# A change to a kernel

A Trainium2 kernel in raw Bass. Each change is traced through the code before it is run; then its result is given, and at the end why.

## The inputs

From the reference program:

~~~python
kernel_name = 'mk_conv_preact_d4_conv_nchw256_r4_29c0bb'
~~~

The reference program's inputs, by name, type and shape:

~~~text
x: float32 [16, 64, 16, 16]
L0_conv_od1_ca: float32 [16, 64]
L0_conv_od1_fs: float32 [64, 16]
L0_conv_od1_fc: float32 [64, 16]
L0_conv_od1_ff: float32 [64, 16]
L0_conv_od1_fw: float32 [64, 16]
L0_conv_od1_sp: float32 [1, 64, 3, 3]
L0_conv_od1_W: float32 [64, 64]
L0_conv_bn1_g: float32 [64]
L0_conv_bn1_b: float32 [64]
L0_conv_bn1_m: float32 [64]
L0_conv_bn1_v: float32 [64]
L0_conv_od2_ca: float32 [16, 64]
L0_conv_od2_fs: float32 [64, 16]
L0_conv_od2_fc: float32 [64, 16]
L0_conv_od2_ff: float32 [128, 16]
L0_conv_od2_fw: float32 [128, 16]
L0_conv_od2_sp: float32 [1, 64, 3, 3]
L0_conv_od2_W: float32 [128, 64]
L0_conv_bn2_g: float32 [128]
L0_conv_bn2_b: float32 [128]
L0_conv_bn2_m: float32 [128]
L0_conv_bn2_v: float32 [128]
L0_conv_proj_w: float32 [64, 128]
L0_conv_bn3_g: float32 [64]
L0_conv_bn3_b: float32 [64]
L0_conv_bn3_m: float32 [64]
L0_conv_bn3_v: float32 [64]
L0_conv_ca_w1: float32 [4, 64]
L0_conv_ca_w2: float32 [64, 4]
L0_conv_sa_w: float32 [1, 2, 7, 7]
L1_conv_Wk: float32 [64, 64]
L1_conv_bk: float32 [64]
L1_conv_Wq: float32 [64, 64]
L1_conv_bq: float32 [64]
L1_conv_Wv: float32 [64, 64]
L1_conv_bv: float32 [64]
L1_conv_Wr: float32 [64, 64]
L1_conv_br: float32 [64]
L1_conv_w_dw: float32 [64, 2]
L2_conv_W3: float32 [64, 64, 3, 3]
L2_conv_W1: float32 [64, 64]
L2_conv_b: float32 [64, 8]
L3_conv_w_qk: float32 [128, 64]
L3_conv_qk_g: float32 [128]
L3_conv_qk_b: float32 [128]
L3_conv_qk_m: float32 [128]
L3_conv_qk_v: float32 [128]
L3_conv_w_v: float32 [64, 64]
L3_conv_v_g: float32 [64]
L3_conv_v_b: float32 [64]
L3_conv_v_m: float32 [64]
L3_conv_v_v: float32 [64]
L3_conv_w_pe: float32 [64, 1, 5, 5]
L3_conv_pe_g: float32 [64]
L3_conv_pe_b: float32 [64]
L3_conv_pe_m: float32 [64]
L3_conv_pe_v: float32 [64]
L3_conv_w_proj: float32 [64, 64]
L3_conv_pr_g: float32 [64]
L3_conv_pr_b: float32 [64]
L3_conv_pr_m: float32 [64]
L3_conv_pr_v: float32 [64]
~~~

## The kernel

This version passes the check below. Parts that the changes do not touch are left out, as marked.

~~~python
from contextlib import ExitStack
import numpy as np
import concourse.bass as bass
from concourse import mybir
P = 128
C = 64
NB = 16
NP = NB // 2
W = 16
HW = W * W
CH = NP // 2
NG = NP // 2
GB = 2 * NG
NK = HW // P
HEADS = 8
HD = C // HEADS
AREA = 4
AP_ = HW // AREA
NT = NP * AREA
MASKED = -1e30
# ... lines 21 to 27 stand in the diff
          ("Wk", 128), ("Wq", 128), ("Wv", 128), ("Wr", 128), ("bv_row", 128), ("bq_row", 128), ("w0_row", 128),
          ("w1_row", 128),
          ("W3", 9 * 128), ("Wc", 128),
          ("qW", 128), ("kW", 128), ("vW", 128), ("pW", 128)]
BN1, BN2, BN3, BNQ, BNK, BNV, BNPE, BNPR = range(8)
PE_HALF = 8
NBN = 10
PARAM = [("g", NBN), ("b", NBN), ("m", NBN), ("v", NBN), ("bk", 1), ("br", 1), ("w0", 1), ("hb", 8), ("pe", 25), ("pe4", 10)]
def places(table):
    at, out = 0, {}
    for name, n in table:
        out[name] = (at, at + n)
# ... lines 40 to 50 stand in the diff
         + [(n, 1) for n in ("ctx", "gate", "taps", "conv", "sum", "spread")]
         + [("y2", 0), ("y3", 0), ("y2", 1), ("y3", 1), ("mlp1",), ("mlp2",), ("h4T", 0), ("h4T", 1), ("conv7",),
            ("add", 0), ("add", 1)]
         + [("norm", 1), ("in1", 0), ("in1", 1), ("pyramid",), ("levels", 0), ("levels", 1), ("levels_T", 0),
            ("levels_T", 1), ("scores1", 0), ("scores1", 1), ("mix", 0), ("mix", 1), ("out1", 0), ("out1", 1)]
         + [("norm", 2), ("het", 0), ("het", 1)])
# ... lines 57 to 76 left out
def program(nc, x_in, const_in, shift_in, weight_in, param_in, out):
# ... lines 78 to 81 left out
    X_AXIS = mybir.AxisListType.X
# ... lines 83 to 87 left out
    with ExitStack() as ctx:
        def sb(name, cols, dt=F32):
            return ctx.enter_context(nc.sbuf_tensor(name, [P, cols], dt))[:, :]
# ... lines 91 to 93 left out
        def bank(n, a=0, b=512):
            return psum[:, n * 512 + a:n * 512 + b]
        X = sb("X", NP * HW).rearrange("p (t n) -> p t n", t=NP)
# ... lines 97 to 100 left out
        def cst(name):
            return const[:, const_at[name][0]:const_at[name][1]]
# ... lines 103 to 106 left out
        ident = cst("ident")
# ... lines 108 to 111 left out
        v_pad = sb("v_pad", NP * 400).rearrange("p (t y x) -> p t y x", t=NP, y=20)
        w4 = sb("w4", 2 * 5 * 32).rearrange("p (h x o) -> p h x o", h=2, x=5)
        small_bytes = [0]
        small = sb("small", 1200)
# ... lines 116 to 119 left out
        bn_s, bn_t, bn_ve = sm(NBN), sm(NBN), sm(NBN)
# ... lines 121 to 130 left out
        mlp_s, cag = sm(NP), sm(NP)
        sT = sm(2 * NK * NB).rearrange("p (c k i) -> p c k i", c=2, k=NK)
        kmax, kbias, ksum, krec = sm(NP), sm(NP), sm(NP), sm(NP)
        lmax, lbias = ([sm(NP) for _ in range(3)] for _ in range(2))
        lsum, lrec = (sm(3 * NP).rearrange("p (t s) -> p t s", t=NP) for _ in range(2))
        pe_w, pe4_w = sm(25), sm(10)
# ... lines 137 to 143 stand in the diff
        def take(cols):
            used[0] += cols
            assert used[0] <= AREA_COLS, used[0]
            return region[:, used[0] - cols:used[0]]
# ... lines 148 to 180 left out
        e_lT = [tokens_of_pairs() for _ in range(3)]
        att = pairs(384, "p (t s c) -> p t s c", s=3)
        ctxT = pairs(128)
        mix, mix2 = e_l[0], e_l[1]
# ... lines 185 to 199 stand in the diff
        v_twice = take(8 * 2 * AP_).rearrange("p (t r m) -> p t r m", t=8, r=2)
        x_loaded = [sem(f"x_loaded{j}") for j in range(CH)]
        pairavg_loaded, const_loaded, param_loaded, w_early, w_late, shift_loaded = (
            sem(n) for n in ("pairavg_loaded", "const_loaded", "param_loaded", "w_early", "w_late", "shift_loaded"))
        stored = [sem(f"stored{r}") for r in range(4)]
        v4_ready = [sem(f"v4_ready{r}") for r in range(2)]
        names = ("half_ready bn_ve_ready bn_pow_ready bias_ready bn_ready row_ready zero_ready zero3_ready diag_ready pe4_ready hetw_ready "
                 "xmean_ready y1_mm h1_ready y2_mm h2_ready y3_mm h3_ready max_ready mean_ready mlp1_mm mlp1_ready "
                 "mlp2_mm cag_ready h4_ready h4T_mm sT_part sT_ready conv7_mm map3_ready map3_mm  "
                 "k_mm  kbias_ready ek_ready ekT_mm ekT_ready xT_mm xT_ready vT_mm vT_ready qT_mm ql_ready "
# ... lines 210 to 216 stand in the diff
        (half_ready, bn_ve_ready, bn_pow_ready, bias_ready, bn_ready, row_ready, zero_ready, zero3_ready, diag_ready, pe4_ready, hetw_ready,
         xmean_ready, y1_mm, h1_ready, y2_mm, h2_ready, y3_mm, h3_ready, max_ready, mean_ready, mlp1_mm, mlp1_ready,
         mlp2_mm, cag_ready, h4_ready, h4T_mm, sT_part, sT_ready, conv7_mm, map3_ready, map3_mm,
         k_mm, kbias_ready, ek_ready, ekT_mm, ekT_ready, xT_mm, xT_ready, vT_mm, vT_ready, qT_mm, ql_ready,
# ... lines 221 to 227 stand in the diff
         map_mm, xs_ready) = ([sem(f"{n}{i + 1}") for i in range(2)] for n in (
             "ctx_mm", "ctx_ready", "gate_mm", "gate_ready", "dyn_ready", "taps_mm", "split_ready", "conv_mm",
             "conv_ready", "sum_mm", "map_ready", "map_mm", "xs_ready"))
        lbias_ready, el_ready, elT_mm, elT_ready = ([sem(f"{n}_{g}") for g in range(2)] for n in (
            "lbias_ready", "el_ready", "elT_mm", "elT_ready"))
        x_ready = [sem(f"x{l}_ready") for l in range(1, 4)]
        gn_mv, gn_avg, gn_var, gn_pow, gn_coef, xn_ready = (
            [sem(f"{n}_{g}") for g in range(2)] for n in ("gn_mv", "gn_avg", "gn_var", "gn_pow", "gn_coef", "xn_ready"))
        ring = {"bulk": [0, 1, 2, 3, 4, 5], "small": [6, 7]}
        claimed = {"bulk": 0, "small": 0}
        reader = {}
        where = {}
        def claim(pe, key, sem_of_reader, value, kind="bulk"):
            n = ring[kind][claimed[kind] % len(ring[kind])]
            claimed[kind] += 1
            if n in reader:
                pe.wait_ge(*reader[n])
            reader[n] = (sem_of_reader, value)
            where[key] = n
            return n
        block = ctx.enter_context(nc.Block())
        @block.tensor
        def _(pe):
            mm, tr = nc.tensor.matmul, nc.tensor.transpose
# ... lines 252 to 259 left out
            def context(i, g):
                _, _, ctx_src, ca, _, _ = conv_in[i]
# ... lines 262 to 269 left out
            def gates(i, g):
                _, ctx_, _, _, gates_w, n_gates = conv_in[i]
# ... lines 272 to 277 left out
            def tap_sums(i, g):
                src = conv_in[i][0]
# ... lines 280 to 288 left out
            def shift_taps(i, g):
# ... lines 290 to 294 left out
                for k in range(NK):
                    for tap in range(9):
                        dy, dx = tap // 3, tap % 3
# ... lines 298 to 451 left out
            def context_out(t):
# ... lines 453 to 455 left out
                mm(bank(n, 0, 128), ctxT[:, t, :], wr_s, start=True, stop=True).then_inc(cw_mm, 1)
# ... lines 457 to 464 left out
            def out_product(t):
# ... lines 466 to 468 left out
                mm(bank(n, 0, HW), mix2[:, t, 0:128], q1[:, t, :], start=True, stop=True).then_inc(y1out_mm, 1)
# ... lines 470 to 486 left out
            def out1(jj, g):
                for t in (4 * g + 2 * jj, 4 * g + 2 * jj + 1):
                    out_product(t)
            def het(jj, g):
                j = 2 * g + jj
                pe.wait_ge(hetw_ready, 1)
                pe.wait_ge(xn_ready[g], 2 * NG + 2 * jj + 2)
                n = claim(pe, ("het", j), x_ready[2], 2 * j + 2)
                for tap in range(9):
                    dy, dx = tap // 3, tap % 3
# ... lines 497 to 507 stand in the diff
                mm(bank(n), wt(w), xn3[:, 2 * j:2 * j + 2, :].rearrange("p t n -> p (t n)"), start=True, stop=True)\
                    .then_inc(mm_sem, 1)
            def block3_v(t, kind):
                pe.wait_ge(v3_ready, t // 2 + 1)
                pe.wait_ge(twice_ready, 2 * (t + 1))
                n = claim(pe, ("va", t), va_ready, 2 * t + 2, kind)
                for a in range(AREA):
                    last = tr(bank(n, a * 128, (a + 1) * 128), v_twice[:, (4 * t + a) % 8, :, :].rearrange("p r m -> p (r m)"),
                              ident)
                last.then_inc(va_mm, 1)
# ... lines 518 to 524 stand in the diff
                              v4[:, j % 2, c, :, :, dx:dx + W], start=(dx == 0), stop=(dx == 4),
# ... lines 526 to 568 stand in the diff
                n = claim(pe, ("y3out", t), yout_ready, t + 1, "M")
                mm(bank(n, 0, HW), wt("pW"), opp[:, t % 2, :], start=True, stop=True).then_inc(y3out_mm, 1)
            def start3():
                for which in "kqv":
                    block3_in(0, which)
            steps = {"norm": group_means, "ctx": context, "gate": gates, "taps": tap_sums, "conv": shift_taps,
                     "sum": sum_parts, "spread": spread, "y1": y1, "y2": y2, "y3": y3, "mlp1": channel_mlp1,
                     "mlp2": channel_mlp2, "h4T": tokens4, "conv7": conv7, "add": add0, "in1": in1, "pyramid": pyramid,
                     "levels": levels1, "levels_T": levels_T, "scores1": scores1, "mix": mix1, "out1": out1, "het": het,
                     "start3": start3}
            for name, *at in SCHEDULE:
                if name in steps:
# ... lines 581 to 610 stand in the diff
            small_n = [0]
            stats_at = {}
# ... lines 613 to 620 left out
            def gn_stats(l, t, src_sem, value):
                dve.wait_ge(src_sem, value)
                v.bn_stats(stats[l][:, t, :], X[:, t, :]).then_inc(dve_small, 1)
# ... lines 624 to 629 left out
            def gn_variance(l, g):
# ... lines 631 to 637 left out
                v.scalar_tensor_tensor(out=gn_ve[l][:, c], in0=gn_d2[l][:, c], scalar=GN_EPS, in1=avg[:, :, 1],
                                       op0=ALU.add, op1=ALU.add).then_inc(gn_var[g], 1)
            def gn_coefs(l, g):
# ... lines 641 to 644 left out
                v.scalar_tensor_tensor(out=gn_nb[l][:, c], in0=avg[:, :, 0], scalar=-1.0, in1=gn_rs[l][:, c],
                                       op0=ALU.mult, op1=ALU.mult).then_inc(gn_coef[g], 1)
            def gn_apply(l, t, dst):
                dve.wait_ge(gn_coef[t // NG], l + 1)
                src = X[:, t, :]
                if len(dst.shape) == 3:
                    src = src.rearrange("p (y x) -> p y x", y=W)
                v.tensor_scalar(dst, src, gn_rs[l][:, t:t + 1], gn_nb[l][:, t:t + 1], ALU.mult, ALU.add)\
                    .then_inc(xn_ready[t // NG], 1)
            dve.wait_ge(param_loaded, 16)
            v.tensor_scalar(bn_ve, par("v"), 1e-5, None, ALU.add).then_inc(bn_ve_ready, 1)
# ... lines 656 to 733 left out
                step(v.tensor_tensor(W3, W3, cst("het").unsqueeze(1).broadcast_to([P, 9, 128]), ALU.mult))
                step(v.tensor_scalar(cst("het"), cst("het"), -1.0, 1.0, ALU.mult, ALU.add))
# ... lines 736 to 822 left out
                v.tensor_tensor(ctxT[:, t, :], bank(n, 384, 512), cst("own"), ALU.mult).then_inc(ctxT_ready, 1)
# ... lines 824 to 829 left out
            def mixing(j):
# ... lines 831 to 849 left out
                for t in ts:
                    dve.wait_ge(cw_mm, t + 1)
                    dve.wait_ge(dve_small, at[t])
                    v.scalar_tensor_tensor(out=mix2[:, t, 0:128], in0=bank(where[("cw", t)], 0, 128),
                                           scalar=krec[:, t:t + 1], in1=mix[:, t, 0:128],
                                           op0=ALU.mult, op1=ALU.add).then_inc(mix_ready, 1)
            def add_out1(t):
                dve.wait_ge(y1out_mm, t + 1)
                v.scalar_tensor_tensor(out=X[:, t, :], in0=bank(where[("y1out", t)], 0, HW), scalar=w0br,
                                       in1=X[:, t, :], op0=ALU.add, op1=ALU.add).then_inc(x_ready[1], 1)
# ... lines 860 to 876 left out
            def out1(jj, g):
# ... lines 878 to 882 left out
            def het(jj, g):
                j = 2 * g + jj
                dve.wait_ge(het_mm, j + 1)
                n = where[("het", j)]
                for q in range(2):
                    t = 2 * j + q
                    v.scalar_tensor_tensor(out=X[:, t, :], in0=bank(n, q * HW, (q + 1) * HW), scalar=hb_sum,
                                           in1=X[:, t, :], op0=ALU.add, op1=ALU.add).then_inc(x_ready[2], 1)
                for t in (2 * j, 2 * j + 1):
# ... lines 892 to 959 stand in the diff
                                       in1=acc[:, t % 4, :], op0=ALU.add, op1=ALU.add).then_inc(opp_ready, 1)
            def add_out3(t):
                dve.wait_ge(y3out_mm, t + 1)
                dve.wait_ge(xt_ready, t + 1)
                if t >= 4:
                    dve.wait_ge(stored[t % 4], 16 * (t // 4))
# ... lines 966 to 1009 stand in the diff
            def gates(i, g):
                act.wait_ge(gate_mm[i], g + 1)
# ... lines 1012 to 1023 left out
            def silu1(g):
                act.wait_ge(dyn_ready[0], 3 * (g + 1))
                for t in range(NG * g, NG * (g + 1)):
                    act.wait_ge(y1_mm, t // 2 + 1)
                    q = t % 2
                    a.activation(h1[:, t, :], bank(where[("y1", t // 2)], q * HW, (q + 1) * HW), ACT.Silu,
                                 scale=sa1[:, 0, t:t + 1], bias=bn_t[:, BN1:BN1 + 1], accum_out=hsum1[:, t:t + 1])\
                        .then_inc(h1_ready, 1)
            def silu2(jj, g):
                act.wait_ge(dyn_ready[1], 3 * (g + 1))
                for t in (4 * g + 2 * jj, 4 * g + 2 * jj + 1):
                    for b in range(2):
                        act.wait_ge(y2_mm, 2 * t + b + 1)
                        a.activation(h2[:, t, b, :], bank(where[("y2", t, b)], 0, HW), ACT.Silu,
                                     scale=sa2[:, b, t:t + 1], bias=bn_t[:, BN2:BN2 + 1]).then_inc(h2_ready, 1)
            def silu3(jj, g):
                for t in (4 * g + 2 * jj, 4 * g + 2 * jj + 1):
                    act.wait_ge(y3_mm, t + 1)
                    a.activation(h3[:, t, :], bank(where[("y3", t)], 0, HW), ACT.Silu, scale=bn_s[:, BN3:BN3 + 1],
                                 bias=bn_t[:, BN3:BN3 + 1], accum_out=hsum3[:, t:t + 1]).then_inc(h3_ready, 1)
# ... lines 1044 to 1051 left out
            def exp_keys(j):
                act.wait_ge(kbias_ready, j + 1)
                for q in range(2):
                    t = 2 * j + q
                    a.activation(ek[:, t, :], bank(where[("k", j)], q * HW, (q + 1) * HW), ACT.Exp,
                                 bias=kbias[:, t:t + 1], accum_out=ksum[:, t:t + 1]).then_inc(ek_ready, 1)
            def copy_T(key, mm_sem, step, j, dst, ready):
                act.wait_ge(mm_sem, step + 1)
                a.activation(dst[:, :, 2 * j:2 * j + 2, :].rearrange("p k t c -> p t k c"),
                             bank(where[(*key, step)]).rearrange("p (t k c) -> p t k c", t=2, k=NK), ACT.Copy)\
                    .then_inc(ready, 1)
            def exp_level(j, s):
# ... lines 1064 to 1066 left out
                for q in range(2):
                    t = 2 * j + q
                    if s == 0:
                        src = xn1[:, t, :]
                    else:
                        src = bank(where[("l", j * 2 + s - 1)], q * HW, (q + 1) * HW)
                    a.activation(e_l[s][:, t, :], src, ACT.Exp, bias=lbias[s][:, t:t + 1],
                                 accum_out=lsum[:, t, s:s + 1]).then_inc(el_ready[j // 2], 1)
            def pyramid_out(g):
                for s in (1, 2):
                    for jn in range(NK):
                        step = (g * 2 + s - 1) * NK + jn
                        act.wait_ge(lT_mm, step + 1)
                        a.activation(lT[s][:, jn, 4 * g:4 * g + 4, :], bank(where[("lT", step)]).rearrange("p (t c) -> p t c", t=4),
                                     ACT.Copy).then_inc(lT_ready, 1)
# ... lines 1082 to 1089 left out
            def channel_softmax(t):
                act.wait_ge(arec_ready, t + 1)
                for s in range(3):
                    last = a.activation(att[:, t, s, :], att[:, t, s, :], ACT.Exp, scale=lrec[:, t, s:s + 1],
                                        bias=abias[:, t, s:s + 1], accum_out=asum[:, t, s:s + 1])
# ... lines 1095 to 1113 left out
            def scores1(jj, g):
                j = 2 * g + jj
                queries_out(j)
                channel_softmax(2 * j)
# ... lines 1118 to 1133 stand in the diff
                a.activation(v_pad[:, 2 * j:2 * j + 2, 2:18, 2:18],
                             bank(where[("v3", j)]).rearrange("p (t y x) -> p t y x", t=2, y=W), ACT.Identity,
                             scale=bn_s[:, BNV:BNV + 1], bias=bn_t[:, BNV:BNV + 1]).then_inc(v3_ready, 1)
            def masked_keys(j, h):
# ... lines 1138 to 1145 stand in the diff
                    act.wait_ge(e3T_mm, u - NE + 1)
                a.activation(e3[:, u % NE, :], s_sub[:, u % NE, :], ACT.Exp, scale=HD ** -0.5).then_inc(e3_ready, 1)
            def probs_out(u):
                act.wait_ge(e3T_mm, u + 1)
# ... lines 1150 to 1163 stand in the diff
                     "levels": levels1, "levels_T": levels_T, "scores1": scores1, "start3": start3}
# ... lines 1165 to 1187 stand in the diff
            g_.memset(half_neg, -0.5).then_inc(half_ready, 1)
            def gn_power(l, g):
                pool.wait_ge(gn_var[g], l + 1)
                c = slice(4 * g, 4 * g + 4)
                g_.tensor_tensor(gn_rs[l][:, c], gn_ve[l][:, c], half_neg[:, 0:4], ALU.pow).then_inc(gn_pow[g], 1)
# ... lines 1193 to 1195 left out
            g_.tensor_tensor(bn_ve, bn_ve, half_neg, ALU.pow).then_inc(bn_pow_ready, 1)
            gn_power(0, 1)
            g_.memset(xn_pad.rearrange("p t y x -> p (t y x)"), 0.0).then_inc(zero_ready, 1)
            g_.memset(v_pad.rearrange("p t y x -> p (t y x)"), 0.0).then_inc(zero3_ready, 1)
            pool.wait_ge(bn_ready, 1)
            g_.tensor_scalar(pe_w, par("pe"), bn_s[:, BNPE:BNPE + 1], None, ALU.mult).then_inc(diag_ready, 1)
            pool.wait_ge(diag_ready, 1)
            pool.wait_ge(const_loaded, 16)
            for h in range(2):
                c = slice(5 * h, 5 * h + 5)
                g_.tensor_scalar(pe4_w[:, c], par("pe4")[:, c], bn_s[:, PE_HALF + h:PE_HALF + h + 1], None, ALU.mult)\
                    .then_inc(pe4_ready, 1)
                pool.wait_ge(pe4_ready, h + 1)
                g_.tensor_tensor(w4[:, h, :, :], cst("eye4").unsqueeze(1).broadcast_to([P, 5, 32]),
                                 pe4_w[:, c].unsqueeze(2).broadcast_to([P, 5, 32]), ALU.mult).then_inc(diag_ready, 1)
            for name, *at in SCHEDULE:
# ... lines 1212 to 1230 stand in the diff
                for t in (2 * j, 2 * j + 1):
                    at = 4 * (t % 2)
                    for r in range(2):
# ... lines 1234 to 1239 stand in the diff
                sp.dma_start(X[:, 2 * j:2 * j + 2, :], x_dram[:, 2 * j:2 * j + 2, :]).then_inc(x_loaded[j], 16)
            load_x(0)
# ... lines 1242 to 1252 left out
            def shifted_values(j):
                sp.wait_ge(v3_ready, j + 1)
                if j >= 2:
                    sp.wait_ge(pe_mm, j - 1)
                for c in range(4):
                    for s in range(PE_ROWS):
                        sp.dma_start(v4[32 * s:32 * s + 32, j % 2, c, :, :, :],
                                     v_pad[32 * c:32 * c + 32, 2 * j:2 * j + 2, s:s + W, :]).then_inc(v4_ready[j % 2], 16)
            sp.wait_ge(x_ready[1], NP)
# ... lines 1262 to 1268 left out
            for r in range(4):
                sp.wait_ge(stored[r], 16 * NP // 4)
# ... lines 1271 to 1277 left out
    at, n = places(table)
# ... lines 1279 to 1284 left out
def constants():
    i = np.arange(P)
    same_group = (i[:, None] // 2 == i[None] // 2) * 0.5
    own = (i[:, None] // C == i[None] // C) * 1.0
    y, x = np.divmod(np.arange(HW), W)
    def blur(ksize, sigma):
# ... lines 1291 to 1295 left out
        dy, dx = y[:, None] - y[None] + r, x[:, None] - x[None] + r
# ... lines 1297 to 1300 left out
    def chunks(m):
        return m.reshape(NK, P, -1).transpose(1, 0, 2).reshape(P, -1)
    het = ((i[:, None] % C) // (C // 8) - i[None] % C) % 2 == 0
    spread = np.zeros((GB, NG, P))
    for t in range(NG):
        for b in range(2):
            spread[2 * t + b, t, b * C:(b + 1) * C] = 1.0
# ... lines 1308 to 1314 stand in the diff
    return const, chunks(pad.reshape(HW, -1) * BF16_ONE).astype(np.uint16)
def layout(i):
    def col(a):
        return np.tile(np.asarray(a).reshape(-1, 1), (P // np.asarray(a).size, 1))
    def row(a):
        return np.broadcast_to(np.tile(np.asarray(a), 2), (P, P))
# ... lines 1321 to 1351 left out
        return np.concatenate([col(a) for a in cols + [pe[:32], pe[32:]]], 1)
    pe4 = i["L3_conv_w_pe"].reshape(2, 32, 5, 5)[:, :, :PE_ROWS].transpose(2, 1, 0, 3).reshape(P, 10)
    param = pack(PARAM, {
        **{k: norms(k) for k in "gbmv"}, "bk": col(i["L1_conv_bk"]), "br": col(i["L1_conv_br"]),
        "w0": col(i["L1_conv_w_dw"][:, 0]), "hb": np.tile(i["L2_conv_b"], (2, 1)),
        "pe": np.tile(i["L3_conv_w_pe"].reshape(C, 25), (2, 1)),
# ... lines 1358 to 1374 left out
~~~

## The check

Each version is built for the chip and then run in the instruction-level simulator with its race detector on. The run must end, and the outputs must be finite and agree with the reference within bounds. A version can fail by a data race, a semaphore race, a deadlock, NaN or inf, wrong values, a read of memory that it has not written, or a refusal by the build. The simulator fills memory that was never written with NaN and refuses most reads of bytes that still belong to an earlier tile.

## Change 1, to the kernel above

~~~diff
--- before.py
+++ after.py
@@ -21,7 +21,7 @@
 BF16_ONE = 0x3F80
 GN_EPS = 1e-5
 CONST = [("pairavg", 128), ("ident", 128), ("own", 128), ("apart", 128), ("fold", 64), ("lap1", 2 * HW),
-         ("lap2", 2 * HW), ("headmask", HEADS), ("het", 128), ("spread", NG * 128), ("sumparts", GB), ("eye4", 32)]
+         ("lap2", 2 * HW), ("headmask", 4), ("het", 128), ("spread", NG * 128), ("sumparts", GB), ("eye4", 32)]
 WEIGHT = [("ca1", 32), ("gates1", 4 * 128), ("sp1", 18), ("W1", 128),
           ("ca2", 32), ("gates2", 6 * 128), ("sp2", 18), ("W2", 128), ("proj", 64), ("caw1", 8), ("caw2", 128),
           ("K7", NK * 2 * HW),
@@ -40,11 +40,10 @@
         at += n
     return out, at
 PE_ROWS = 4
-KM_ACT = 5
-KM_DVE = HEADS - KM_ACT
-STEPS_MORE = 9
-DVE_TAPS = [(dy, dx) for dy in range(PE_ROWS, 5) for dx in range(5)]
-ND = len(DVE_TAPS)
+HG = 4
+STEPS_MORE = 12
+POOL_TAPS = [(dy, dx) for dy in range(PE_ROWS, 5) for dx in range(5)]
+ND = len(POOL_TAPS)
 def level_step(jj, s):
     return jj if s == 0 else 2 + 2 * jj + s - 1
 CHAIN = ([("norm", 0)] + [(n, 0) for n in ("ctx", "gate", "taps", "conv", "sum", "spread")] + [("y1",)]
@@ -137,7 +136,7 @@
         amax, abias, asum, arec = (sm(3 * NP).rearrange("p (t s) -> p t s", t=NP) for _ in range(4))
         qmax, qsum, qrec = (sm(NP * NK * 2) for _ in range(3))
         smax = sb("smax", NT * HEADS).rearrange("p (t h) -> p t h", t=NT)
-        orec = sb("orec", NT * HEADS).rearrange("p (t h) -> p t h", t=NT)
+        orec = sb("orec", NT * HEADS).rearrange("p (t g h) -> p t g h", t=NP, g=4)
         AREA_COLS = 33300
         region = sb("region", AREA_COLS)
         used = [0]
@@ -185,15 +184,14 @@
         wr_s = sb("wr_s", 128)
         used[0] = 0
         xn3 = take(NP * HW).rearrange("p (t n) -> p t n", t=NP)
-        qb = take(NT * 128).rearrange("p (t b n) -> p t b n", t=NT, b=2)
-        k3 = take(2 * 512).rearrange("p (s n) -> p s n", s=2)
-        km = take(2 * 8 * 512).rearrange("p (s t h m) -> p s t h m", s=2, t=8, h=HEADS)
+        q3, k3 = (take(2 * 512).rearrange("p (s t m) -> p s t m", s=2, t=8) for _ in range(2))
+        km = take(2 * 4 * 512).rearrange("p (s t h m) -> p s t h m", s=2, t=8, h=HG)
         va = take(NT * 144).rearrange("p (t b h e) -> p t b h e", t=NT, b=2, h=HEADS, e=9)
         NE = 4
         s_sub = take(NE * 512).rearrange("p (r n) -> p r n", r=NE)
         e3 = take(NE * 512).rearrange("p (r n) -> p r n", r=NE)
         e3T = take(NE * 512).rearrange("p (r n) -> p r n", r=NE)
-        ob = take(8 * 128).rearrange("p (t b c) -> p t b c", t=8, b=2)
+        ob = take(2 * 256).rearrange("p (s a c) -> p s a c", s=2, a=2)
         acc, opp, yout = (xn_pad.rearrange("p t y x -> p (t y x)")[:, a * HW:b * HW].rearrange("p (s n) -> p s n", n=HW)
                           for a, b in ((0, 4), (4, 6), (6, 10)))
         v4 = take(2 * 4 * 2 * 320).rearrange("p (s c t y x) -> p s c t y x", s=2, c=4, t=2, y=16)
@@ -210,7 +208,7 @@
                  " qsub_ready qexp_ready   qsm_ready q_mm q_ready "
                  "lT_mm lT_ready l_mm  a_mm amask_ready ctxT_ready "
                  "amax_ready arec_ready att_ready cw_mm mix_ready y1out_mm  "
-                 "het_mm q3_mm q3_ready k3_mm k3_ready km_act km_dve  v3_mm v3_ready twice_ready va_mm va_ready pe_mm acc_start acc_step "
+                 "het_mm q3_mm q3_ready k3_mm k3_ready km_ready v3_mm v3_ready twice_ready va_mm va_ready pe_mm acc_start acc_step "
                  "s_mm smax_ready ssub_ready e3_ready e3T_mm e3T_ready o_mm orec_ready ob_ready oT_mm opp_ready "
                  "y3out_mm xt_ready yout_ready dve_small").split()
         S = {n: sem(n) for n in names}
@@ -221,7 +219,7 @@
          qsub_ready, qexp_ready, qsm_ready, q_mm, q_ready,
          lT_mm, lT_ready, l_mm, a_mm, amask_ready, ctxT_ready,
          amax_ready, arec_ready, att_ready, cw_mm, mix_ready, y1out_mm,
-         het_mm, q3_mm, q3_ready, k3_mm, k3_ready, km_act, km_dve, v3_mm, v3_ready, twice_ready, va_mm, va_ready, pe_mm, acc_start, acc_step,
+         het_mm, q3_mm, q3_ready, k3_mm, k3_ready, km_ready, v3_mm, v3_ready, twice_ready, va_mm, va_ready, pe_mm, acc_start, acc_step,
          s_mm, smax_ready, ssub_ready, e3_ready, e3T_mm, e3T_ready, o_mm, orec_ready, ob_ready, oT_mm, opp_ready,
          y3out_mm, xt_ready, yout_ready, dve_small) = (S[n] for n in names)
         (ctx_mm, ctx_ready, gate_mm, gate_ready, dyn_ready, taps_mm, split_ready, conv_mm, conv_ready, sum_mm, map_ready,
@@ -497,11 +495,11 @@
                     last = mm(bank(n), W3[:, tap, :], xn_pad[:, 2 * j:2 * j + 2, dy:dy + W, dx:dx + W],
                               start=(tap == 0), stop=(tap == 8))
                 last.then_inc(het_mm, 1)
-            ring.update(S=[0, 1, 2], T=[3], M=[4], pos=[5])
-            claimed.update(S=0, T=0, M=0, pos=0)
+            ring.update(S=[0, 1, 2, 3], T=[4], M=[5], pos=[6], o=[7])
+            claimed.update(S=0, T=0, M=0, pos=0, o=0)
             def block3_in(j, which):
                 pe.wait_ge(xn_ready[j // 2], 3 * NG + 2 * (j % 2) + 2)
-                key, w, mm_sem, ready, v = {"q": ("q3", "qW", q3_mm, q3_ready, 2 * j + 2),
+                key, w, mm_sem, ready, v = {"q": ("q3", "qW", q3_mm, q3_ready, j + 1),
                                             "k": ("k3", "kW", k3_mm, k3_ready, j + 1),
                                             "v": ("v3", "vW", v3_mm, v3_ready, j + 1)}[which]
                 n = claim(pe, (key, j), ready, v, "M")
@@ -518,7 +516,7 @@
             def block3_pos(j, dx):
                 if dx == 0:
                     pe.wait_ge(v4_ready[j % 2], 16 * 16 * (j // 2 + 1))
-                    claim(pe, ("pe", j), acc_start, 2 * j + 2, "pos")
+                    claim(pe, ("pe", j), acc_start, j + 1, "pos")
                 n = where[("pe", j)]
                 for c in range(4):
                     last = mm(bank(n)[32 * c:32 * c + 32, :], w4[:, c % 2, dx, :],
@@ -526,43 +524,52 @@
                               tile_position=(0, 32 * c))
                 if dx == 4:
                     last.then_inc(pe_mm, 1)
-            def scores3(u):
-                j = u // 8
-                if u % 8 == 0:
-                    pe.wait_ge(q3_ready, 2 * j + 2)
-                    pe.wait_ge(km_act, KM_ACT * (j + 1))
-                    pe.wait_ge(km_dve, KM_DVE * (j + 1))
-                n = claim(pe, ("s", u), ssub_ready, u + 1, "S")
-                mm(bank(n), qb[:, u, :, :].rearrange("p b n -> p (b n)"),
-                   km[:, j % 2, u % 8, :, :].rearrange("p h m -> p (h m)"), start=True, stop=True).then_inc(s_mm, 1)
-            def probs_T(u):
-                pe.wait_ge(e3_ready, u + 1)
-                n = claim(pe, ("e3T", u), e3T_ready, u + 1, "T")
-                for hp in range(HEADS // 2):
-                    last = tr(bank(n, hp * 128, (hp + 1) * 128), e3[:, u % NE, hp * 128:(hp + 1) * 128], ident)
+            def scores3(t):
+                j = t // 2
+                if t % 2 == 0:
+                    pe.wait_ge(q3_ready, j + 1)
+                    pe.wait_ge(km_ready, HG * (j + 1))
+                banks = [claim(pe, ("s", 4 * t + r), ssub_ready, 4 * t + r + 1, "S") for r in range(4)]
+                for a2 in range(2):
+                    for c in range(2):
+                        a = 4 * (t % 2) + 2 * a2 + c
+                        for r in range(4):
+                            rows = slice(32 * r, 32 * r + 32)
+                            last = mm(bank(banks[r], a2 * 256, a2 * 256 + 256)[64 * c:64 * c + 64, :],
+                                      q3[rows, j % 2, a, :], km[rows, j % 2, a, :, :].rearrange("p h m -> p (h m)"),
+                                      start=True, stop=True, tile_position=(32 * r, 64 * c))
+                            if a2 == 1 and c == 1:
+                                last.then_inc(s_mm, 1)
+            def probs_T(w):
+                pe.wait_ge(e3_ready, w + 1)
+                n = claim(pe, ("e3T", w), e3T_ready, w + 1, "T")
+                for q in range(4):
+                    last = tr(bank(n, q * 128, (q + 1) * 128), e3[:, w % NE, q * 128:(q + 1) * 128], ident)
                 last.then_inc(e3T_mm, 1)
-            def values3(u):
-                pe.wait_ge(e3T_ready, u + 1)
-                if u % 4 == 0:
-                    pe.wait_ge(va_ready, 2 * (u // 4) + 2)
-                t, a = divmod(u, AREA)
-                if a == 0:
-                    claim(pe, ("o", t), ob_ready, 2 * t + 2, "small")
-                dst = bank(where[("o", t)])[:, 0:AREA * 72].rearrange("p (a h e) -> p a h e", a=AREA, h=HEADS)
-                for hp in range(HEADS // 2):
-                    for b in range(2):
-                        half = slice(64 * b, 64 * b + 64)
-                        last = mm(dst[half, a, 2 * hp:2 * hp + 2, :].rearrange("p h e -> p (h e)"),
-                                  e3T[:, u % NE, hp * 128 + 64 * b:hp * 128 + 64 * b + 64],
-                                  va[:, u, b, 2 * hp:2 * hp + 2, :].rearrange("p h e -> p (h e)"),
-                                  start=True, stop=True)
+            def values3(w):
+                pe.wait_ge(e3T_ready, w + 1)
+                t, r = divmod(w, 4)
+                b, hh = divmod(r, 2)
+                if r == 0:
+                    pe.wait_ge(va_ready, 2 * t + 2)
+                    claim(pe, ("o", t), ob_ready, t + 1, "o")
+                dst = bank(where[("o", t)])[:, 0:AREA * 72].rearrange("p (a b h e) -> p a b h e", a=2, b=2, h=HEADS)
+                for a2 in range(2):
+                    for hp in range(2):
+                        h = 4 * hh + 2 * hp
+                        at = (2 * a2 + hp) * 128
+                        for c in range(2):
+                            half = slice(64 * c, 64 * c + 64)
+                            last = mm(dst[half, a2, b, h:h + 2, :].rearrange("p h e -> p (h e)"),
+                                      e3T[:, w % NE, at + 64 * c:at + 64 * c + 64],
+                                      va[:, 4 * t + 2 * a2 + c, b, h:h + 2, :].rearrange("p h e -> p (h e)"),
+                                      start=True, stop=True)
                 last.then_inc(o_mm, 1)
             def back3(t):
-                pe.wait_ge(ob_ready, 2 * t + 2)
-                n = claim(pe, ("oT", t), opp_ready, t + 1, "M")
-                for a in range(AREA):
-                    last = mm(bank(n, a * AP_, (a + 1) * AP_), ob[:, (4 * t + a) % 8, :, :].rearrange("p b c -> p (b c)"),
-                              cst("fold"), start=True, stop=True)
+                pe.wait_ge(ob_ready, t + 1)
+                n = claim(pe, ("oT", t), opp_ready, t + 1, "T")
+                for a2 in range(2):
+                    last = tr(bank(n, a2 * 128, a2 * 128 + 128), ob[:, t % 2, a2, :], ident)
                 last.then_inc(oT_mm, 1)
             def out3(t):
                 pe.wait_ge(opp_ready, t + 1)
@@ -581,30 +588,31 @@
                     steps[name](*at)
             scores3(0)
             pe.wait_ge(diag_ready, 3)
-            for u in range(NT + STEPS_MORE):
-                j, r = divmod(u, 8)
-                if u + 1 < NT:
-                    scores3(u + 1)
-                if 3 <= u < NT + 3:
-                    probs_T(u - 3)
-                if 4 <= u < NT + 4:
-                    values3(u - 4)
-                if j + 1 < CH and r in (0, 2, 4):
-                    block3_in(j + 1, "qkv"[r // 2])
-                if u == 0:
+            for w in range(NT + STEPS_MORE):
+                t, r = divmod(w, 4)
+                j, r8 = divmod(w, 8)
+                if r == 0 and 1 <= t < NP:
+                    scores3(t)
+                if 2 <= w < NT + 2:
+                    probs_T(w - 2)
+                if 4 <= w < NT + 4:
+                    values3(w - 4)
+                if r == 1 and 0 <= t - 2 < NP:
+                    back3(t - 2)
+                if r == 3 and 0 <= t - 2 < NP:
+                    out3(t - 2)
+                if j + 1 < CH and r8 in (0, 2, 4):
+                    block3_in(j + 1, "kqv"[r8 // 2])
+                if w == 0:
                     block3_v(0, "M")
-                if r == 6 and j + 1 < CH:
+                if r8 == 6 and j + 1 < CH:
                     block3_v(2 * (j + 1), "M")
-                if u == 1 or (r == 0 and 1 <= j < CH):
+                if w == 1 or (r8 == 0 and 1 <= j < CH):
                     block3_v(2 * j + 1, "pos")
-                if j < CH and 2 <= r < 7:
-                    block3_pos(j, r - 2)
-                if u == 1:
+                if j < CH and 2 <= r8 < 7:
+                    block3_pos(j, r8 - 2)
+                if w == 1:
                     group_means(3, 1)
-                if u >= 9 and u % 4 == 1 and (u - 9) // 4 < NP:
-                    back3((u - 9) // 4)
-                if u >= 11 and u % 4 == 3 and (u - 11) // 4 < NP:
-                    out3((u - 11) // 4)
         @block.vector
         def _(dve):
             v = nc.vector
@@ -892,68 +900,40 @@
                     gn_stats(3, t, x_ready[2], t + 1)
                 if jj:
                     gn_aggr(3, g)
-            def masked_keys(j, h):
-                dve.wait_ge(k3_ready, j + 1)
-                if j >= 2:
-                    dve.wait_ge(s_mm, 8 * (j - 1))
-                v.tensor_scalar(km[:, j % 2, :, h, :], k3[:, j % 2, :].rearrange("p (t m) -> p t m", t=8),
-                                cst("headmask")[:, h:h + 1], None, ALU.mult).then_inc(km_dve, 1)
             def values_in(t):
                 dve.wait_ge(va_mm, t + 1)
                 if t == 0:
-                    dve.wait_ge(zero3_ready, 6)
+                    dve.wait_ge(zero3_ready, 4)
                 src = bank(where[("va", t)]).rearrange("p (a g h d) -> p a g h d", a=AREA, g=8, h=2)
                 for hh in range(2):
                     half = slice(64 * hh, 64 * hh + 64)
                     dst = va[half, 4 * t:4 * t + 4, :, :, :].rearrange("p t b (g h) e -> p t (b g) h e", h=2)
                     v.tensor_copy(dst[:, :, :, hh, 0:8], src[half, :, :, hh, :]).then_inc(va_ready, 1)
-            def tap(t, i):
-                dy, dx = DVE_TAPS[i]
-                win = v_pad[:, t, dy:dy + W, dx:dx + W]
-                a = acc[:, t % 4, :].rearrange("p (y x) -> p y x", y=W)
-                if i == 0:
-                    dve.wait_ge(pe_mm, t // 2 + 1)
-                    q = t % 2
-                    prev = bank(where[("pe", t // 2)], q * HW, (q + 1) * HW).rearrange("p (y x) -> p y x", y=W)
-                    done_sem = acc_start
-                else:
-                    if i == 1:
-                        dve.wait_ge(acc_start, t + 1)
-                    else:
-                        dve.wait_ge(acc_step, (ND - 1) * 2 * (t // 2) + 2 * (i - 2) + t % 2 + 1)
-                    prev, done_sem = a, acc_step
-                v.scalar_tensor_tensor(out=a, in0=win, scalar=pe_w[:, 5 * PE_ROWS + i:5 * PE_ROWS + i + 1], in1=prev,
-                                       op0=ALU.mult, op1=ALU.add).then_inc(done_sem, 1)
-            def softmax_max(u):
-                dve.wait_ge(s_mm, u + 1)
-                src = bank(where[("s", u)]).rearrange("p (h m) -> p h m", h=HEADS)
-                v.tensor_reduce(smax[:, u, :], src, X_AXIS, ALU.max).then_inc(smax_ready, 1)
-            def softmax_in(u):
-                src = bank(where[("s", u)]).rearrange("p (h m) -> p h m", h=HEADS)
-                dve.wait_ge(smax_ready, u + 1)
-                if u >= NE:
-                    dve.wait_ge(e3_ready, u - NE + 1)
-                v.tensor_tensor(s_sub[:, u % NE, :].rearrange("p (h m) -> p h m", h=HEADS), src,
-                                smax[:, u, :].unsqueeze(2).broadcast_to([P, HEADS, AP_]), ALU.subtract)\
+            def softmax_max(w):
+                dve.wait_ge(s_mm, w + 1)
+                src = bank(where[("s", w)]).rearrange("p (h m) -> p h m", h=HEADS)
+                v.tensor_reduce(smax[:, w, :], src, X_AXIS, ALU.max).then_inc(smax_ready, 1)
+            def softmax_in(w):
+                src = bank(where[("s", w)]).rearrange("p (h m) -> p h m", h=HEADS)
+                dve.wait_ge(smax_ready, w + 1)
+                if w >= NE:
+                    dve.wait_ge(e3_ready, w - NE + 1)
+                v.tensor_tensor(s_sub[:, w % NE, :].rearrange("p (h m) -> p h m", h=HEADS), src,
+                                smax[:, w, :].unsqueeze(2).broadcast_to([P, HEADS, AP_]), ALU.subtract)\
                     .then_inc(ssub_ready, 1)
             def normalise(t):
-                dve.wait_ge(o_mm, AREA * (t + 1))
+                dve.wait_ge(o_mm, 4 * (t + 1))
                 if t >= 2:
                     dve.wait_ge(oT_mm, t - 1)
-                src = bank(where[("o", t)], 0, AREA * 72).rearrange("p (a h e) -> p a h e", a=AREA, h=HEADS)
-                own_tiles = slice(AREA * t, AREA * (t + 1))
-                v.reciprocal(orec[:, own_tiles, :], src[:, :, :, 8]).then_inc(orec_ready, 1)
+                src = bank(where[("o", t)], 0, AREA * 72).rearrange("p (g h e) -> p g h e", g=4, h=HEADS)
+                v.reciprocal(orec[:, t, :, :], src[:, :, :, 8]).then_inc(orec_ready, 1)
                 dve.wait_ge(orec_ready, t + 1)
-                at = AREA * (t % 2)
-                for b in range(2):
-                    half = slice(64 * b, 64 * b + 64)
-                    v.tensor_tensor(ob[half, at:at + AREA, b, :].rearrange("p a (h d) -> p a h d", h=HEADS),
-                                    src[half, :, :, 0:8],
-                                    orec[half, own_tiles, :].unsqueeze(3).broadcast_to([64, AREA, HEADS, HD]),
-                                    ALU.mult).then_inc(ob_ready, 1)
+                v.tensor_tensor(ob[:, t % 2, :, :].rearrange("p a (b h d) -> p (a b) h d", b=2, h=HEADS), src[:, :, :, 0:8],
+                                orec[:, t, :, :].unsqueeze(3).broadcast_to([P, 4, HEADS, HD]), ALU.mult)\
+                    .then_inc(ob_ready, 1)
             def add_pos(t):
                 dve.wait_ge(oT_mm, t + 1)
-                dve.wait_ge(acc_step, (ND - 1) * 2 * (t // 2 + 1) - 1 + t % 2)
+                dve.wait_ge(acc_step, 2 * ND * (t // 2) + 2 * ND - 1 + t % 2)
                 if t >= 2:
                     dve.wait_ge(y3out_mm, t - 1)
                 v.scalar_tensor_tensor(out=opp[:, t % 2, :], in0=bank(where[("oT", t)], 0, HW), scalar=bn_t[:, BNPE:BNPE + 1],
@@ -966,44 +946,34 @@
                 v.scalar_tensor_tensor(out=yout[:, t % 4, :], in0=bank(where[("y3out", t)], 0, HW),
                                        scalar=bn_s[:, BNPR:BNPR + 1], in1=X[:, t, :], op0=ALU.mult, op1=ALU.add)\
                     .then_inc(yout_ready, 1)
-            def start3():
-                for h in range(KM_ACT, HEADS):
-                    masked_keys(0, h)
             steps = {"norm": norm, "ctx": context, "gate": gates, "taps": split_taps, "spread": map_input,
                      "later_weights": later_weights, "y3": pool_max, "mlp1": channel_mlp1, "h4T": tokens4,
                      "conv7": mean4, "add": add0, "in1": in1, "levels": levels1, "scores1": scores1, "mix": mix1,
-                     "out1": out1, "het": het, "start3": start3}
+                     "out1": out1, "het": het}
             for name, *at in SCHEDULE:
                 if name in steps:
                     steps[name](*at)
             dve.wait_ge(diag_ready, 3)
-            for u in range(NT + STEPS_MORE):
-                j, r = divmod(u, 8)
-                if u < NT:
-                    softmax_max(u)
-                for at, taps in ((7, (0,)), (8, (1,)), (9, (2, 3)), (10, (4,))):
-                    if u >= at and (u - at) % 8 == 0 and (u - at) // 8 < CH:
-                        for i in taps:
-                            for q in range(2):
-                                tap((u - at) // 8 * 2 + q, i)
-                if u < NT:
-                    softmax_in(u)
-                if u in (1, 2):
-                    values_in(u - 1)
-                if r == 7 and j + 1 < CH:
+            for w in range(NT + STEPS_MORE):
+                t, r = divmod(w, 4)
+                j, r8 = divmod(w, 8)
+                if r == 0 and 0 <= t - 2 < NP:
+                    normalise(t - 2)
+                if r == 0 and 0 <= t - 3 < NP:
+                    add_out3(t - 3)
+                if w < NT:
+                    softmax_max(w)
+                    softmax_in(w)
+                if w in (1, 2):
+                    values_in(w - 1)
+                if r8 == 7 and j + 1 < CH:
                     values_in(2 * (j + 1))
-                if r == 1 and 1 <= j < CH:
+                if r8 == 1 and 1 <= j < CH:
                     values_in(2 * j + 1)
-                if j + 1 < CH and 3 <= r < 3 + KM_DVE:
-                    masked_keys(j + 1, KM_ACT + r - 3)
-                if u == 2:
+                if w == 2:
                     norm(3, 1)
-                if u >= 8 and u % 4 == 0 and (u - 8) // 4 < NP:
-                    normalise((u - 8) // 4)
-                if u >= 10 and u % 4 == 2 and (u - 10) // 4 < NP:
-                    add_pos((u - 10) // 4)
-                if u >= 12 and u % 4 == 0 and (u - 12) // 4 < NP:
-                    add_out3((u - 12) // 4)
+                if r == 2 and 0 <= t - 2 < NP:
+                    add_pos(t - 2)
         @block.scalar
         def _(act):
             a = nc.scalar
@@ -1118,16 +1088,13 @@
                 channel_softmax(2 * j + 1)
             def block3_q(j):
                 act.wait_ge(q3_mm, j + 1)
-                if j == 0:
-                    act.wait_ge(zero3_ready, 2)
-                src = bank(where[("q3", j)]).rearrange("p (t n) -> p t n", t=8)
-                for b in range(2):
-                    half = slice(64 * b, 64 * b + 64)
-                    a.activation(qb[half, 8 * j:8 * j + 8, b, :], src[half, :, :], ACT.Identity,
-                                 scale=bn_s[half, BNQ:BNQ + 1], bias=bn_t[half, BNQ:BNQ + 1]).then_inc(q3_ready, 1)
+                if j >= 2:
+                    act.wait_ge(s_mm, 8 * (j - 1))
+                a.activation(q3[:, j % 2, :, :].rearrange("p t m -> p (t m)"), bank(where[("q3", j)]), ACT.Identity,
+                             scale=bn_s[:, BNQ:BNQ + 1], bias=bn_t[:, BNQ:BNQ + 1]).then_inc(q3_ready, 1)
             def block3_k(j):
                 act.wait_ge(k3_mm, j + 1)
-                a.activation(k3[:, j % 2, :], bank(where[("k3", j)]), ACT.Identity,
+                a.activation(k3[:, j % 2, :, :].rearrange("p t m -> p (t m)"), bank(where[("k3", j)]), ACT.Identity,
                              scale=bn_s[:, BNK:BNK + 1], bias=bn_t[:, BNK:BNK + 1]).then_inc(k3_ready, 1)
             def block3_v(j):
                 act.wait_ge(v3_mm, j + 1)
@@ -1138,8 +1105,15 @@
                 act.wait_ge(k3_ready, j + 1)
                 if j >= 2:
                     act.wait_ge(s_mm, 8 * (j - 1))
-                a.activation(km[:, j % 2, :, h, :], k3[:, j % 2, :].rearrange("p (t m) -> p t m", t=8),
-                             ACT.Copy, scale=cst("headmask")[:, h:h + 1]).then_inc(km_act, 1)
+                a.activation(km[:, j % 2, :, h, :], k3[:, j % 2, :, :],
+                             ACT.Copy, scale=cst("headmask")[:, h:h + 1]).then_inc(km_ready, 1)
+            def pos_out(j):
+                act.wait_ge(pe_mm, j + 1)
+                if j >= 2:
+                    act.wait_ge(opp_ready, 2 * j - 2)
+                at = 2 * (j % 2)
+                a.activation(acc[:, at:at + 2, :].rearrange("p s n -> p (s n)"), bank(where[("pe", j)]), ACT.Copy)\
+                    .then_inc(acc_start, 1)
             def exp3(u):
                 act.wait_ge(ssub_ready, u + 1)
                 if u >= NE:
@@ -1150,14 +1124,11 @@
                 if u >= NE:
                     act.wait_ge(o_mm, u - NE + 1)
                 a.activation(e3T[:, u % NE, :], bank(where[("e3T", u)]), ACT.Copy).then_inc(e3T_ready, 1)
-            def shifted_input(t):
-                act.wait_ge(xn_ready[t // NG], 3 * NG + t % NG + 1)
-                a.activation(X[:, t, :], X[:, t, :], ACT.Identity, bias=bn_t[:, BNPR:BNPR + 1]).then_inc(xt_ready, 1)
             def start3():
                 block3_k(0)
                 block3_q(0)
                 block3_v(0)
-                for h in range(KM_ACT):
+                for h in range(HG):
                     masked_keys(0, h)
             steps = {"gate": gates, "conv": conv_out, "sum": sum_out, "y1": silu1, "y2": silu2, "y3": silu3,
                      "mlp2": channel_gate, "conv7": spatial_gate, "in1": in1, "pyramid": pyramid_out,
@@ -1165,23 +1136,23 @@
             for name, *at in SCHEDULE:
                 if name in steps:
                     steps[name](*at)
-            for u in range(NT + 3):
-                j, r = divmod(u, 8)
-                if u >= 3:
-                    probs_out(u - 3)
-                if u < NT:
-                    exp3(u)
+            for w in range(NT + 2):
+                j, r8 = divmod(w, 8)
+                if w >= 2:
+                    probs_out(w - 2)
+                if w < NT:
+                    exp3(w)
                 if j + 1 < CH:
-                    if r == 0:
+                    if r8 == 0:
+                        block3_k(j + 1)
+                    if r8 == 2:
                         block3_q(j + 1)
-                    if r == 2:
-                        block3_k(j + 1)
-                    if r == 4:
+                    if r8 == 4:
                         block3_v(j + 1)
-                    for h in {3: (0, 1), 4: (2,), 5: (3,), 6: (4,)}.get(r, ()):
+                    for h in {1: (0,), 3: (1,), 5: (2,), 6: (3,)}.get(r8, ()):
                         masked_keys(j + 1, h)
-                if u % 4 == 1 and u // 4 < NP:
-                    shifted_input(u // 4)
+                if r8 == 7 and j < CH:
+                    pos_out(j)
         @block.gpsimd
         def _(pool):
             g_ = nc.gpsimd
@@ -1212,19 +1183,27 @@
                 if name == "norm" and at[0] in (1, 2):
                     gn_power(*at)
             pool.wait_ge(x_ready[1], NP)
-            g_.memset(qb.rearrange("p t b n -> p (t b n)"), 0.0).then_inc(zero3_ready, 1)
+            g_.memset(va.rearrange("p t b h e -> p (t b h e)"), 0.0).then_inc(zero3_ready, 1)
             gn_power(3, 0)
-            g_.memset(va.rearrange("p t b h e -> p (t b h e)"), 0.0).then_inc(zero3_ready, 1)
-            g_.memset(ob.rearrange("p t b c -> p (t b c)"), 0.0).then_inc(zero3_ready, 1)
             for hh in range(2):
-                pool.wait_ge(zero3_ready, 4 + hh)
+                pool.wait_ge(zero3_ready, 2 + hh)
                 half = slice(64 * hh, 64 * hh + 64)
                 ones = va[half, :, :, :, :].rearrange("p t b (g h) e -> p (t b g) h e", h=2)
                 g_.memset(ones[:, :, hh, 8], 1.0).then_inc(zero3_ready, 1)
-            pool.wait_ge(zero3_ready, 6)
-            for j in range(CH):
-                if j == 1:
-                    gn_power(3, 1)
+            def shifted_input(t):
+                pool.wait_ge(xn_ready[t // NG], 3 * NG + t % NG + 1)
+                g_.tensor_scalar(X[:, t, :], X[:, t, :], bn_t[:, BNPR:BNPR + 1], None, ALU.add).then_inc(xt_ready, 1)
+            def taps(j):
+                pool.wait_ge(acc_start, j + 1)
+                for i, (dy, dx) in enumerate(POOL_TAPS):
+                    for t in (2 * j, 2 * j + 1):
+                        a = acc[:, t % 4, :].rearrange("p (y x) -> p y x", y=W)
+                        if i:
+                            pool.wait_ge(acc_step, 2 * ND * j + 2 * (i - 1) + t % 2 + 1)
+                        g_.scalar_tensor_tensor(out=a, in0=v_pad[:, t, dy:dy + W, dx:dx + W],
+                                                scalar=pe_w[:, 5 * PE_ROWS + i:5 * PE_ROWS + i + 1], in1=a,
+                                                op0=ALU.mult, op1=ALU.add).then_inc(acc_step, 1)
+            def values_twice(j):
                 pool.wait_ge(v3_ready, j + 1)
                 if j:
                     pool.wait_ge(va_mm, 2 * j)
@@ -1234,6 +1213,14 @@
                         g_.tensor_copy(v_twice[:, at:at + 4, r, :].rearrange("p t (y x) -> p t y x", y=4),
                                        v_pad[:, t, 2:18, 2:18].rearrange("p (t y) x -> p t y x", t=4))\
                             .then_inc(twice_ready, 1)
+            values_twice(0)
+            gn_power(3, 1)
+            for t in range(NP):
+                shifted_input(t)
+            for j in range(CH):
+                if j + 1 < CH:
+                    values_twice(j + 1)
+                taps(j)
         @block.sync
         def _(sp):
             def load_x(j):
@@ -1308,7 +1295,7 @@
     const = pack(CONST, {
         "ident": np.eye(P), "pairavg": same_group, "own": own, "apart": (1.0 - own) * MASKED,
         "fold": np.concatenate([np.eye(64)] * 2), "lap1": chunks(np.eye(HW) - b1), "lap2": chunks(b1 - b2),
-        "headmask": (i[:, None] % C // HD == np.arange(HEADS)[None]) * 1.0, "het": het * own,
+        "headmask": (i[:, None] % 32 // HD == np.arange(4)[None]) * 1.0, "het": het * own,
         "spread": spread.reshape(GB, -1), "sumparts": np.concatenate([np.eye(GB)] * 3), "eye4": np.concatenate([np.eye(32)] * 4)})
     pad = np.zeros((HW, 18, 18))
     pad[np.arange(HW), y + 1, x + 1] = 1.0
~~~

### Trace

1. The diff in order.
- CONST: `headmask` shrinks to 4 columns.
- Constants: `HG`, `STEPS_MORE=12`, and `POOL_TAPS` with ND=5.
- `orec` is re-viewed as (t, g, h).
- Region: `qb` goes, `q3` appears, `km` halves, `ob` becomes two slots of 256. Everything after `xn3` moves.
- Semaphores: `km_ready` replaces `km_act` and `km_dve`.
- PE: rings are S=0-3, T=4, M=5, pos=6, o=7. Scores use row tiles, `values3` is re-indexed, and `back3` becomes transposes on T.
- DVE: the taps and masked keys go, and `normalise` becomes one multiply.
- ACT: `block3_q` is one write without the `zero3_ready` wait. `pos_out` is new and `shifted_input` leaves.
- Host: the mask becomes `i % 32 // HD`.

2. Region. The columns are xn3 0-2048, q3 to 3072, k3 to 4096, km to 8192, va to 12800, s_sub to 14848, e3 to 16896, e3T to 18944, ob to 19456, v4 to 24576, v_twice to 25600. This is under 33300. Can the moved `va` memset hit live block 2 data? Pool waits `x_ready[1]` at NP. That count comes from `add_out1`, which follows every `y1out_mm`, the end of the block 2 chain. Closed for the printed users.

3. Score meaning. Partitions 32r..32r+31 hold batch half b=r//2, heads 4(r%2)..+3. The new mask picks the head within those 32 rows. The matmul has K=32, M=64, N=4*64=256. Its output is partitions 64c..64c+63, columns a2*256..+256 of `banks[r]`. The four (a2, c) pairs fill the whole 128x512 bank, so `softmax_max` reads no unwritten bytes. Each product is single, so the second `start=True` clears only bits.

4. Do row tiles collide in a bank? Here row tile r writes only bank r; the two c values are column tiles on different partitions. The inc sits on the last matmul of each bank, and matmuls complete in program order. `tile_position=(32 * r, 64 * c)` matches the start partitions of both operands and of the output.

5. Values. With w=4t+r, `divmod(r, 2)` gives b and hh, matching step 3. Block 2*a2+hp of e3T has partitions (head parity, m) and columns 64c+n. The right side `va[:, 4t+2a2+c, b, h:h+2]` is zero except in the matching parity half, with ones in column 8. The output fills 288 columns in order (a2, b, h, e). `normalise` reads g=(a2, b), and `ob` merges a stride 128 with b stride 64. `back3` transposes to channel × (c, n) at a2*128, which is pixel 64*(2a2+c)+n. Values agree; `opp` gets 256 columns.

6. First trips. Before the loop `scores3(0)` waits q3_ready 1 and km_ready 4, both from ACT `start3`. At w=0 `block3_in(1,"k")` uses bank 5, then `block3_v(0,"M")` waits k3_ready 2, which ACT gives at w=0 after `exp3(0)`. `twice_ready` 2 comes from `values_twice(0)`, placed before Pool's wait in `gn_power(3, 1)`. At w=1 `block3_v(1,"pos")` needs twice_ready 4, also from that call. `group_means(3,1)` then runs; if it falls on bank 6 it waits va_ready 4, and DVE does `values_in(1)` before `norm(3, 1)` at w=2. No cycle.

7. Middle trip.
- w=8: PE waits ssub_ready 5..8 and km_ready 8 (ACT w=6). The o claim waits ob_ready 1, and DVE normalises at the top of w=8 with o_mm 4 from PE w=7. `block3_v(3,"pos")` waits acc_start 1 from ACT `pos_out(0)` at w=7, where pe_mm 1 came at PE w=6.
- w=9: `back3(0)` takes bank 4 after e3T_ready 8.
- w=10: `probs_T(8)` waits opp_ready 1. DVE `add_pos(0)` at w=10 needs oT_mm 1, acc_step 9 and e3_ready 7 for its preceding `softmax_in(10)`, none of which needs `probs_T(8)`.
- w=11-12: `out3(0)` waits q3_ready 3 on bank 5. The next M claim waits yout_ready 1, which DVE gives at w=12 before its softmax.
- w=14-16: `block3_v(4)` needs twice_ready 10 from Pool after `taps(0)`. `out3(1)` needs va_ready 10 (DVE w=15), and DVE w=16 supplies yout_ready 2.

8. Last trips. ACT copies e3T for w=31 at its w=33. `values3(31)` is at 35, `normalise(7)` at 36, `back3(7)` at 37, `add_pos(7)` at 38, `out3(7)` at 39, `add_out3(7)` at 40. The loop reaches 43. Every tile is covered.

9. Pool taps. Within j the increments run t0, t1 per tap. For i=1, t0 waits 10j+1 and t1 waits 10j+2, each its own producer. `add_pos` waits 10j+9 or 10j+10, the two last taps. `pos_out(2)` overwrites acc slots 0-1 after opp_ready 2. All operands are SBUF, as Pool requires, and `acc` over `xn_pad` is written only after the het matmuls in PE order.

10. `shifted_input` writes X[t] after xn_ready 12+t%4+1, so the normalising read has finished. `add_out3` waits xt_ready t+1. Store and `shifted_values` ordering on SP is left out, but the yout and pe_mm steps it can wait on fall at the same trips (12+4t and 8j+6).

11. `values_in` now waits zero3_ready 4: v_pad 1, va 2, ones 3 and 4.

12. Who orders the `v_pad` memset before ACT's `block3_v(0)`, now that `act.wait_ge(zero3_ready, 2)` is gone? Pool issues that memset long before `gn_power(3, 0)`. Its gn_pow leads through the coefficients, xn_ready, PE v3_mm, to ACT. The GPSIMD page says a core starts instruction N+1 only after finishing its share of N, and completion needs all eight cores. So completion of the pow covers each core's share of the memset. The order holds, though by in-order Pool completion and not by a direct count.

13. Can the builder object? Pool's `scalar_tensor_tensor` and a 32-row by 64-column tile are new forms. The Trainium skill gives 32-aligned row and column groups; it does not list Pool's scalar_tensor_tensor. No printed line refuses either.

14. Nothing traced fails: values, counts and bank reuse agree. The riskiest new access is ACT's write into `v_pad` without its former wait, closed by `gn_power(3, 0)` following the memset on Pool. Residual risk is that order in the race detector and the new operand forms. The forecast is a pass.

Verdict before the run: it passes the check (chance of passing: 72 in 100).

### Result

The version was refused by the build.

~~~text
ValueError: I-3462: Engine Pool is invalid for TensorScalarPtr instruction. Must be DVE. A scalar_tensor_tensor runs only on the Vector engine (DVE), and the compiler refuses the program. Use nc.vector.scalar_tensor_tensor
  line 1359, in kernel: program(nc, *args, out)
  line 1156, in program: @block.gpsimd
  line 1223, in _: taps(j)
  line 1203, in taps: g_.scalar_tensor_tensor(out=a, in0=v_pad[:, t, dy:dy + W, dx:dx + W],
~~~

## Trying a fix

The build refuses `scalar_tensor_tensor` on Pool: the instruction runs only on DVE. Line 1223 is the call `taps(j)` in the Pool block, and line 1203 is the `g_.scalar_tensor_tensor` inside it. The change moved the ND=5 taps from DVE to Pool and kept the fused form. No other printed Pool line uses it. Step 13 named the form but found nothing that refuses it. A repair must keep the taps on Pool and form the same acc plus window times weight from accepted operations: `tensor_scalar` with a `[P, 1]` scalar and `tensor_tensor`, both already used on Pool. It also needs a product buffer, a semaphore between product and sum, and a guard on buffer reuse. Moving the taps back to DVE would undo the change's division of work.

~~~diff
--- before.py
+++ after.py
@@ -197,4 +197,5 @@
         v4 = take(2 * 4 * 2 * 320).rearrange("p (s c t y x) -> p s c t y x", s=2, c=4, t=2, y=16)
         v_twice = take(8 * 2 * AP_).rearrange("p (t r m) -> p t r m", t=8, r=2)
+        tap_product = take(2 * HW).rearrange("p (s y x) -> p s y x", s=2, y=W)
         x_loaded = [sem(f"x_loaded{j}") for j in range(CH)]
         pairavg_loaded, const_loaded, param_loaded, w_early, w_late, shift_loaded = (
@@ -209,5 +210,5 @@
                  "lT_mm lT_ready l_mm  a_mm amask_ready ctxT_ready "
                  "amax_ready arec_ready att_ready cw_mm mix_ready y1out_mm  "
-                 "het_mm q3_mm q3_ready k3_mm k3_ready km_ready v3_mm v3_ready twice_ready va_mm va_ready pe_mm acc_start acc_step "
+                 "het_mm q3_mm q3_ready k3_mm k3_ready km_ready v3_mm v3_ready twice_ready va_mm va_ready pe_mm acc_start acc_step tap_ready "
                  "s_mm smax_ready ssub_ready e3_ready e3T_mm e3T_ready o_mm orec_ready ob_ready oT_mm opp_ready "
                  "y3out_mm xt_ready yout_ready dve_small").split()
@@ -220,5 +221,5 @@
          lT_mm, lT_ready, l_mm, a_mm, amask_ready, ctxT_ready,
          amax_ready, arec_ready, att_ready, cw_mm, mix_ready, y1out_mm,
-         het_mm, q3_mm, q3_ready, k3_mm, k3_ready, km_ready, v3_mm, v3_ready, twice_ready, va_mm, va_ready, pe_mm, acc_start, acc_step,
+         het_mm, q3_mm, q3_ready, k3_mm, k3_ready, km_ready, v3_mm, v3_ready, twice_ready, va_mm, va_ready, pe_mm, acc_start, acc_step, tap_ready,
          s_mm, smax_ready, ssub_ready, e3_ready, e3T_mm, e3T_ready, o_mm, orec_ready, ob_ready, oT_mm, opp_ready,
          y3out_mm, xt_ready, yout_ready, dve_small) = (S[n] for n in names)
@@ -1199,9 +1200,12 @@
                     for t in (2 * j, 2 * j + 1):
                         a = acc[:, t % 4, :].rearrange("p (y x) -> p y x", y=W)
-                        if i:
-                            pool.wait_ge(acc_step, 2 * ND * j + 2 * (i - 1) + t % 2 + 1)
-                        g_.scalar_tensor_tensor(out=a, in0=v_pad[:, t, dy:dy + W, dx:dx + W],
-                                                scalar=pe_w[:, 5 * PE_ROWS + i:5 * PE_ROWS + i + 1], in1=a,
-                                                op0=ALU.mult, op1=ALU.add).then_inc(acc_step, 1)
+                        n = 2 * ND * j + 2 * i + t % 2
+                        if n >= 2:
+                            pool.wait_ge(acc_step, n - 1)
+                        g_.tensor_scalar(tap_product[:, n % 2, :, :], v_pad[:, t, dy:dy + W, dx:dx + W],
+                                         pe_w[:, 5 * PE_ROWS + i:5 * PE_ROWS + i + 1], None, ALU.mult)\
+                            .then_inc(tap_ready, 1)
+                        pool.wait_ge(tap_ready, n + 1)
+                        g_.tensor_tensor(a, tap_product[:, n % 2, :, :], a, ALU.add).then_inc(acc_step, 1)
             def values_twice(j):
                 pool.wait_ge(v3_ready, j + 1)
~~~

Both new operations are forms that Pool already builds. Product n waits for sum n-2, which frees its slot and supplies the previous tap; sum n waits for product n. The `acc_step` total is unchanged, so `add_pos` keeps its counts. The region ends at 26112 of 33300, and `tap_ready` restores the semaphore count before the change. The remaining risk is a second fault hidden by the refusal: the 32-row score tiles or the order of the `v_pad` memset. Chance of passing: 77 in 100.

The patched version failed with a data race.

~~~text
RaceCondition: Serialization hazard (Pool instruction with Q7 core 0 writing SBUF partitions 64-79 then Pool instruction with Q7 core 4 writing SBUF partitions 64-79): the earlier instruction is Pool instruction #24 and engine Pool is only synchronized with Pool instructions through #23 when the current instruction issues; two Q7 cores both reading, or both writing, the same 16 SBUF partitions at the same time can corrupt data and hang the Pool engine (seen on trn2 hardware). Make the Pool engine wait for the earlier instruction's completion before it issues the current one.
Earlier instruction:
I-3431 :  PL Memset wait:S[zero3_ready]>=3 out=[dt.float32@region_set+2139409:[[33300, 64], [18, 256]]] mode=Const constant=1065353216  update:S[zero3_ready]++1
Current instruction:
[cut]
~~~

### A second try, on top of the first

The first fault is gone: the program builds, and the run shows a race that the refusal had hidden. The earlier instruction is Pool's #24, the ones memset for `hh` = 1, with `wait:S[zero3_ready]>=3`. It starts at partition 64, so its core 0 writes partitions 64-79. A later full-height Pool write gives those partitions to core 4. The current instruction is cut; the next one in the code is `values_twice(0)`'s copy into `v_twice`. It waits for `v3_ready` 1, which does not cover #24, so Pool is synchronized only through #23. Change 1 removed `pool.wait_ge(zero3_ready, 6)` with the `qb` and `ob` memsets and put nothing in its place. The memsets now count `v_pad` 1, `va` 2, ones 3 and 4. A wait for 4 after the ones loop covers every later Pool write.

~~~diff
--- before.py
+++ after.py
@@ -1192,4 +1192,5 @@
                 ones = va[half, :, :, :, :].rearrange("p t b (g h) e -> p (t b g) h e", h=2)
                 g_.memset(ones[:, :, hh, 8], 1.0).then_inc(zero3_ready, 1)
+            pool.wait_ge(zero3_ready, 4)
             def shifted_input(t):
                 pool.wait_ge(xn_ready[t // NG], 3 * NG + t % NG + 1)
~~~

Count 4 is the last increment of `zero3_ready`, made by #24 itself, so Pool waits only for its own issued work and no deadlock arises. The loop's wait for 3 already separates the two ones memsets, and every later printed Pool operation starts at partition 0. No space or semaphore is added. What remains is a fault later in the run, in the 32-row score tiles, the counts of the taps or the left-out SP waits. Chance of passing: 80 in 100.

The patched version passed the check.

The last run confirms both repairs together in the simulator; the patched version was not run on a chip. The patch cures the refusal and the Pool hazard, and the taps stay on Pool. It gives up the fused tap: each tap now takes two instructions, and the patch spends 512 region columns, one semaphore and the overlap of the last ones memset with the next Pool work. The wait for `zero3_ready` 4 was tested on top of the first patch.

## Why change 1 failed

The opcode rule comes from the build's message: a `scalar_tensor_tensor` belongs to the Vector engine. Before the change, the taps were issued there by `tap(t, i)` on `v`, which protected them.

The second rule concerns Pool's own order. The Q7 cores of a Pool compute instruction are counted from the start partition of its operand, so two Pool instructions that start at different partitions can put two cores on the same 16 partitions. Before the change, the wait after the ones memsets did this.

On a chip. The build refuses this version, so no program exists and nothing reaches a chip.

The trace in hindsight. Step 13 went wrong. It named "Pool's `scalar_tensor_tensor`" as a new form and closed with "No printed line refuses either", so missing refusal was taken as permission. Step 9 had checked the counts and that the operands are in SBUF, but not the opcode. The printed code gave a hint: every `scalar_tensor_tensor` of the passing kernel in the printed lines is on `v`, while Pool's printed compute uses `tensor_scalar`, `tensor_tensor`, `tensor_copy` and `memset`. The hint is not proof; the rule had to be known.

Step 11 recounted `zero3_ready` for the reader on DVE, but no step asked what Pool itself had lost with its removed wait. The diff shows that line going, and the half-height memset just above it is the reason to keep one.

Step 12 follows each core's share from the `v_pad` memset to the pow. Both operands start at partition 0, so each core keeps its partitions there. The patched version adds no wait in ACT's `block3_v` and passed. The `acc_step` counts of steps 7 and 9 hold in the patched version too.

To carry over. When a change moves an instruction from the Vector engine to Pool, check that the opcode itself is accepted there, besides operand memory and ordering; `scalar_tensor_tensor` is refused on Pool, and a multiply and an add as separate instructions replace it. When it also removes a Pool wait, check whether that wait separated Pool instructions with different start partitions.
